# A change to a kernel

A Trainium2 kernel in raw Bass. Each change is traced through the code before it is run; then its result is given, and at the end why.

## The inputs

From the reference program:

~~~python
kernel_name = 'mk_adj_ffn_d1_adj_r2_e9e28b'
~~~

The reference program's inputs, by name, type and shape:

~~~text
x: float32 [4096, 128]
adj: int32 [4096, 4096]
L0_gnn_weight: float32 [256, 128]
L0_gnn_bias: float32 [128]
L0_ffn_Wr: float32 [128, 8]
L0_ffn_br: float32 [8]
L0_ffn_W1: float32 [8, 128, 256]
L0_ffn_b1: float32 [8, 256]
L0_ffn_W2: float32 [8, 256, 128]
L0_ffn_b2: float32 [8, 128]
L0_ffn_gamma: float32 [128]
L0_ffn_beta: float32 [128]
~~~

## The kernel

This version passes the check below.

~~~python
import math
from contextlib import ExitStack
import concourse.bass as bass
from concourse import mybir
from concourse.alu_op_type import AluOpType as ALU
F32 = mybir.dt.float32
F32R = mybir.dt.float32r
F16 = mybir.dt.float16
I32 = mybir.dt.int32
U32 = mybir.dt.uint32
ACT = mybir.ActivationFunctionType
AX = mybir.AxisListType
def gnn_moe_kernel(nc, x, adj, gnn_weight, gnn_bias, Wr, br, W1, b1, W2, b2, gamma, beta, out):
    P = 128
    Q, L = 4, 32
    N, D = x.shape
    E, _, F = W1.shape
    T = N // P
    QS = N // Q
    EPS = 1e-5
    CAPACITY = float(math.ceil(N * 1.25 / E))
    TOPK = 2
    NC = F // P
    HC = TOPK * NC
    TC = 4
    NF = T // TC
    FW = TC * P
    LAST = T - 1
    SLOTS = 8
    DW = 2 * D + 1
    FILL, WARM = 6, 22
    with ExitStack() as ctx:
        def sb(name, shape, dt=F32):
            return ctx.enter_context(nc.sbuf_tensor(name, shape, dt))
        def sem(name):
            return ctx.enter_context(nc.semaphore(name))
        adj_16 = [sb(f"adj_16_{s}", [P, Q, QS], F16) for s in range(SLOTS)]
        adj_t = [sb(f"adj_t{s}", [P, T // 2, P, 2], F16) for s in range(4)]
        y_parts = sb("y_parts", [P, T, DW], F16)
        x_res = sb("x_res", [P, T, D])
        xs = sb("xs", [P, T, D])
        xn_hi = sb("xn_hi", [P, T * P], F32R)
        xn_lo = sb("xn_lo", [P, T * P], F32R)
        w1_hi = sb("w1_hi", [P, TOPK * F], F32R)
        w1_lo = sb("w1_lo", [P, TOPK * F], F32R)
        b1_rows = sb("b1_rows", [E * NC, P])
        b1_all = sb("b1_all", [P, E * NC])
        wg = sb("wg", [P, 2, D])
        bg_all = sb("bg_all", [P, D])
        wr = sb("wr", [P, E])
        br_all = sb("br_all", [P, E])
        gamma_all = sb("gamma_all", [P, D])
        beta_all = sb("beta_all", [P, D])
        ident = sb("ident", [P, P])
        avg = sb("avg", [P, P])
        neg_half = sb("neg_half", [P, 8])
        eps_const = sb("eps_const", [P, 2])
        ones_col = sb("ones_col", [P, 1])
        col_sum = sb("col_sum", [P, NF])
        bn6 = sb("bn6", [P, T, 6])
        mv1 = sb("mv1", [P, T, 2])
        rstd1 = sb("rstd1", [P, T])
        bn6b = sb("bn6b", [P, 2, 6])
        mv2 = sb("mv2", [P, T, 2])
        var2 = sb("var2", [P, 1])
        rstd2 = sb("rstd2", [P, T])
        rdeg = sb("rdeg", [P, 2])
        scale_16 = sb("scale_16", [P, 1], F16)
        scale_32 = sb("scale_32", [P, 2])
        (LOGITS, NEG_MAX_1, EXP_1, SUM_1, INV_SUM, WEIGHTS_1, WR_MEAN, INV_LOAD, SCALED, NEG_MAX_2, EXP_2, SUM_2,
         WEIGHTS_2, TOP, NEG_MAX_3, EXP_3, SUM_3, SCALE, TOP_WEIGHTS, REST_SUM, WR_SUMS, WR_REST, UNREAD) = range(23)
        route = sb("route", [P, 23, E])
        top_idx = sb("top_idx", [P, 8], U32)
        b1_sel = sb("b1_sel", [P, TOPK, NC])
        b2_sel = sb("b2_sel", [P, D])
        was_16 = [adj_16[s][:, :, :].rearrange("p m s -> p (m s)").bitcast(F32) for s in range(SLOTS)]
        was_turned = [adj_t[s][:, :, :, :].rearrange("p b r e -> p (b r e)").bitcast(F32) for s in range(2)]
        w2_sel = was_16[5][:, 0:HC * D].rearrange("p (k d) -> p k d", k=HC)
        hid = [[was_turned[s][:, k * FW:(k + 1) * FW] for k in range(HC)] for s in range(2)]
        w1_all = was_16[0]
        w2_all = was_16[1].rearrange("p (k d) -> p k d", k=E * NC)
        b2_all = was_16[2][:, 0:E * D]
        x_turned = [xs[:, s * TC:(s + 1) * TC, :].rearrange("p t d -> p (t d)") for s in range(2)]
        w_squared = xs[:, 2 * TC, :]
        def slots(home, n, tiles):
            return [was_16[home][:, n * FW + s * tiles * D:n * FW + (s + 1) * tiles * D]
                    .rearrange("p (t d) -> p t d", t=tiles) for s in range(2)]
        skip, ysum, centred = slots(3, 0, TC), slots(3, 2, 2), slots(3, 3, 2)
        result = [slots(4, s, 2) for s in range(2)]
        bn6c = [sb(f"bn6c{h}", [P, 2, 6]) for h in range(2)]
        mv3 = [sb(f"mv3_{h}", [P, 2, 2]) for h in range(2)]
        var3 = [sb(f"var3_{h}", [P, 2]) for h in range(2)]
        rstd3 = [sb(f"rstd3_{h}", [P, 2]) for h in range(2)]
        bank = [ctx.enter_context(nc.psum_tensor(f"bank{i}", [P, 512], F32)) for i in range(8)]
        p_agg = [bank[s][:, 0:DW] for s in range(4)]
        p_wmean, p_wsq = bank[0][:, 0:2 * D], bank[1][:, 0:D]
        p_turn = [bank[4], bank[5]]
        p_col, p_logit, p_b1 = bank[7][:, 0:1], bank[7][:, 8:8 + E], bank[7][:, P:P + E * NC]
        p_y = [[bank[4 + 2 * s + h][:, 0:2 * P] for h in range(2)] for s in range(2)]
        def p_lin(t, part):
            g, j = t // TC, t % TC
            home = (bank[6], bank[7], bank[2], bank[3])[2 * (g % 2) + j // 2]
            c = (j % 2) * 2 * D + part * D
            return home[:, c:c + D]
        x_in = [sem(f"x_in{h}") for h in range(2)]
        wg_in = sem("wg_in")
        weights_in = sem("weights_in")
        consts_set = sem("consts_set")
        w1_in = sem("w1_in")
        w2_in = sem("w2_in")
        b2_in = sem("b2_in")
        adj_in = [[sem(f"adj_in{s}_{k}") for k in range(Q)] for s in range(SLOTS)]
        pool_step = sem("pool_step")
        wmean_done = sem("wmean_done")
        wc_done = sem("wc_done")
        wsq_done = sem("wsq_done")
        wsq_summed = sem("wsq_summed")
        wsq_max = sem("wsq_max")
        inv_rms = sem("inv_rms")
        scale_done = sem("scale_done")
        w_scaled = sem("w_scaled")
        scale_spread = sem("scale_spread")
        bn1_done = sem("bn1_done")
        stats1_done = sem("stats1_done")
        rstd1_done = sem("rstd1_done")
        xt_done = sem("xt_done")
        xt_copied = sem("xt_copied")
        lin_done = sem("lin_done")
        y_hi_done = sem("y_hi_done")
        y_lo_done = sem("y_lo_done")
        self_added = sem("self_added")
        bias_added = sem("bias_added")
        turned = sem("turned")
        agg_done = sem("agg_done")
        rdeg_done = sem("rdeg_done")
        hi_added = sem("hi_added")
        x2_done = sem("x2_done")
        bn2_done = sem("bn2_done")
        stats2_done = sem("stats2_done")
        var2_done = sem("var2_done")
        rstd2_done = sem("rstd2_done")
        norm2_done = sem("norm2_done")
        beta_added = sem("beta_added")
        xnt_done = sem("xnt_done")
        xnt_copied = sem("xnt_copied")
        xn_lo_done = sem("xn_lo_done")
        w1_ready = sem("w1_ready")
        b1_ready = sem("b1_ready")
        chain = sem("chain")
        col_summed = sem("col_summed")
        wr_scaled = sem("wr_scaled")
        b1_turned = sem("b1_turned")
        b1_kept = sem("b1_kept")
        logits_done = sem("logits_done")
        exp_asked = sem("exp_asked")
        exp_done = sem("exp_done")
        sel_done = sem("sel_done")
        hid_mm_done = sem("hid_mm_done")
        gelu_done = sem("gelu_done")
        y_mm_done = sem("y_mm_done")
        skip_done = sem("skip_done")
        ysum_done = sem("ysum_done")
        bn3_done = sem("bn3_done")
        stats3_done = sem("stats3_done")
        var3_done = sem("var3_done")
        rstd3_done = sem("rstd3_done")
        centred_done = sem("centred_done")
        result_done = sem("result_done")
        stored = [[sem(f"stored{s}_{h}") for h in range(2)] for s in range(2)]
        x_q = x.rearrange("(q h b a e) f -> h q a b (e f)", q=Q, h=2, a=L, e=2)
        out_t = out.rearrange("(q b a e) f -> b e q a f", q=Q, a=L, e=2)
        adj_v = adj.rearrange("(m b c e) (q s) -> b e q c m s", m=Q, c=L, e=2, q=Q)
        block = ctx.enter_context(nc.Block())
        def load_x(queue, h, q):
            queue.dma_start(x_res[L * q:L * q + L, h * T // 2:(h + 1) * T // 2, :], x_q[h, q]).then_inc(x_in[h], 16)
        @block.sync
        def _(sp):
            for h in range(2):
                for q in range(2):
                    load_x(sp, h, q)
            for dst, src in (
                    (bg_all[:, :], gnn_bias.partition_broadcast(P)),
                    (wr[:, :], Wr),
                    (br_all[:, :], br.partition_broadcast(P)),
                    (gamma_all[:, :], gamma.partition_broadcast(P)),
                    (beta_all[:, :], beta.partition_broadcast(P)),
                    (b1_rows[:, :], b1.rearrange("e (c f) -> (e c) f", c=NC))):
                sp.dma_start(dst, src).then_inc(weights_in, 16)
            for q in range(Q):
                sp.wait_ge(adj_in[LAST % SLOTS][q], 16 * (T // SLOTS))
            sp.wait_ge(turned, 4 * (T - SLOTS + 2))
            sp.dma_start(w1_all.rearrange("d (e f) -> d e f", e=E), W1.rearrange("e d f -> d e f"))\
              .then_inc(w1_in, 16)
            sp.dma_start(w2_all, W2.rearrange("e (c f) d -> f (e c) d", c=NC)).then_inc(w2_in, 16)
            sp.wait_ge(turned, 4 * (T - SLOTS + 3))
            sp.dma_start(b2_all, b2.rearrange("e d -> (e d)").partition_broadcast(P)).then_inc(b2_in, 16)
            for p in range(2 * NF):
                s, h = p // 2 % 2, p % 2
                for t in range(2):
                    sp.wait_ge(result_done, 2 * p + t + 1)
                    sp.dma_start(out_t[p, t], result[s][h][:, t, :]).then_inc(stored[s][h], 16)
            for s in range(2):
                for h in range(2):
                    sp.wait_ge(stored[s][h], 16 * NF)
        @block.scalar
        def _(act):
            act.dma_start(wg[:, :, :], gnn_weight.rearrange("(h f) o -> f h o", h=2)).then_inc(wg_in, 16)
            for h in range(2):
                for q in range(2, Q):
                    load_x(act, h, q)
            def copy_xt(g):
                act.wait_ge(xt_done, g + 1)
                if g >= 2:
                    act.wait_ge(lin_done, TC * (g - 1))
                act.activation(x_turned[g % 2], p_turn[g % 2][:, :], ACT.Copy).then_inc(xt_copied, 1)
            def high_y(g):
                act.wait_ge(rstd1_done, g + 1)
                for t in range(TC * g, TC * g + TC):
                    act.wait_ge(lin_done, t // 2 * 2 + 2)
                    act.activation(y_parts[:, t, 0:D], p_lin(t, 0), ACT.Copy, scale=rstd1[:, t:t + 1])\
                       .then_inc(y_hi_done, 1)
            def keep_high(g):
                act.wait_ge(xnt_done, TC * g + TC)
                act.activation(xn_hi[:, g * FW:(g + 1) * FW], p_turn[g % 2][:, :], ACT.Copy,
                               accum_out=col_sum[:, g:g + 1]).then_inc(xnt_copied, 1)
            copy_xt(0)
            for g in range(1, NF + 1):
                if g < NF:
                    copy_xt(g)
                high_y(g - 1)
            for g in range(NF - 1):
                keep_high(g)
            act.wait_ge(xnt_done, T)
            act.activation(xn_hi[:, (NF - 1) * FW:NF * FW], p_turn[(NF - 1) % 2][:, :], ACT.Copy).then_inc(xnt_copied, 1)
            act.wait_ge(exp_asked, 1)
            act.activation(route[:, EXP_1, :], route[:, LOGITS, :], ACT.Exp, bias=route[:, NEG_MAX_1, 0:1],
                           accum_out=route[:, SUM_1, 0:1]).then_inc(exp_done, 1)
            act.wait_ge(exp_asked, 2)
            act.activation(route[:, EXP_2, :], route[:, SCALED, :], ACT.Exp, bias=route[:, NEG_MAX_2, 0:1],
                           accum_out=route[:, SUM_2, 0:1]).then_inc(exp_done, 1)
            act.wait_ge(exp_asked, 3)
            act.activation(route[:, EXP_3, 0:TOPK], route[:, TOP, 0:TOPK], ACT.Exp, bias=route[:, NEG_MAX_3, 0:1],
                           accum_out=route[:, SUM_3, 0:1]).then_inc(exp_done, 1)
            act.activation(route[:, UNREAD, 0:1], neg_half[:, 0:1], ACT.Gelu)
            for f in range(NF):
                for k in range(HC):
                    if f == 0 and k % NC == 0:
                        act.wait_ge(b1_ready, k // NC + 1)
                    act.wait_ge(hid_mm_done, HC * f + k + 1)
                    if k == 0 and f >= 2:
                        act.wait_ge(y_mm_done, TC * f - TC)
                    act.activation(hid[f % 2][k], bank[k][:, :], ACT.Gelu,
                                   bias=b1_sel[:, k // NC, k % NC:k % NC + 1]).then_inc(gelu_done, 1)
        @block.gpsimd
        def _(pool):
            pool.memset(avg[:, :], 1.0 / P).then_inc(consts_set, 1)
            pool.memset(ident[:, :], 0.0).then_inc(pool_step, 1)
            pool.wait_ge(pool_step, 1)
            pool.affine_select(out=ident[:, :], in_=ident[:, :], compare_op=ALU.not_equal, fill=1.0, base=0,
                               pattern=[[-1, P]], channel_multiplier=1).then_inc(consts_set, 1)
            pool.memset(neg_half[:, :], -0.5).then_inc(consts_set, 1)
            pool.memset(eps_const[:, :], EPS).then_inc(consts_set, 1)
            pool.memset(ones_col[:, :], 1.0).then_inc(consts_set, 1)
            def load(i):
                s = i % SLOTS
                if i >= SLOTS:
                    pool.wait_ge(turned, 4 * (i - SLOTS) + 4)
                for q in (0, 2, 1, 3):
                    pool.dma_start(adj_16[s][L * q:L * q + L, :, :], adj_v[i // 2, i % 2, q]).then_inc(adj_in[s][q], 16)
            for i in range(4):
                load(i)
            pool.wait_ge(consts_set, 5)
            pool.wait_ge(wsq_max, 1)
            pool.tensor_tensor(scale_32[:, 1:2], scale_32[:, 0:1], neg_half[:, 0:1], ALU.pow).then_inc(inv_rms, 1)
            def first_deviations(g):
                r = rstd1[:, TC * g:TC * g + TC]
                pool.wait_ge(stats1_done, TC * g + TC)
                pool.tensor_scalar(r, mv1[:, TC * g:TC * g + TC, 1], EPS, None, ALU.add).then_inc(pool_step, 1)
                pool.wait_ge(pool_step, 2 + g)
                pool.tensor_tensor(r, r, neg_half[:, 0:TC], ALU.pow).then_inc(rstd1_done, 1)
            for g in range(2):
                first_deviations(g)
            pool.wait_ge(scale_done, 1)
            pool.tensor_copy(y_parts[:, :, 2 * D:DW], scale_16[:, :].unsqueeze(1).broadcast_to([P, T, 1]))\
                .then_inc(scale_spread, 1)
            for g in range(2, NF):
                first_deviations(g)
                if g % 2 == 0 or g == NF - 1:
                    load(3 + (g + 1) // 2)
            pool.wait_ge(weights_in, 16 * 6)
            for g in range(NF):
                pool.wait_ge(self_added, TC * g + TC)
                pool.tensor_tensor(x_res[:, TC * g:TC * g + TC, :], x_res[:, TC * g:TC * g + TC, :],
                                   bg_all[:, :].unsqueeze(1).broadcast_to([P, TC, D]), ALU.add).then_inc(bias_added, 1)
                if g == 2 or g == 4:
                    load(SLOTS + g // 2 - 1)
            def inverse_deviation(i):
                pool.wait_ge(stats2_done, i + 1)
                if i >= 1:
                    pool.wait_ge(rstd2_done, i)
                pool.tensor_tensor(var2[:, :], mv2[:, i, 1:2], eps_const[:, 0:1], ALU.add).then_inc(var2_done, 1)
                pool.wait_ge(var2_done, i + 1)
                pool.tensor_tensor(rstd2[:, i:i + 1], var2[:, :], neg_half[:, 0:1], ALU.pow).then_inc(rstd2_done, 1)
            def add_beta(i):
                pool.wait_ge(norm2_done, i + 1)
                pool.tensor_tensor(x_res[:, i, :], x_res[:, i, :], beta_all[:, :], ALU.add).then_inc(beta_added, 1)
            for i in range(T):
                inverse_deviation(i)
                if i + 2 + SLOTS < T:
                    load(i + 2 + SLOTS)
                if i >= 1:
                    add_beta(i - 1)
            add_beta(LAST)
            def skips(f):
                pool.tensor_tensor(skip[f % 2], xs[:, TC * f:TC * f + TC, :],
                                   b2_sel[:, :].unsqueeze(1).broadcast_to([P, TC, D]), ALU.add)\
                    .then_inc(skip_done, 1)
            def rstds(p, h):
                pool.wait_ge(stats3_done, 2 * p + 2)
                pool.tensor_tensor(var3[h][:, :], mv3[h][:, :, 1], eps_const[:, :], ALU.add).then_inc(var3_done, 1)
                pool.wait_ge(var3_done, p + 1)
                pool.tensor_tensor(rstd3[h][:, :], var3[h][:, :], neg_half[:, 0:2], ALU.pow)\
                    .then_inc(rstd3_done, 1)
            pool.wait_ge(sel_done, 1)
            skips(0)
            skips(1)
            for f in range(NF):
                for h in range(2):
                    rstds(2 * f + h, h)
                if f + 2 < NF:
                    pool.wait_ge(ysum_done, 2 * f + 2)
                    skips(f + 2)
        @block.vector
        def _(dve):
            def stats1(g):
                for t in range(TC * g, TC * g + TC):
                    dve.bn_stats(bn6[:, t, :], x_res[:, t, :]).then_inc(bn1_done, 1)
                for t in range(TC * g, TC * g + TC):
                    dve.wait_ge(bn1_done, t + 1)
                    dve.bn_aggr(mv1[:, t, :], bn6[:, t, :]).then_inc(stats1_done, 1)
            dve.wait_ge(wmean_done, 1)
            dve.tensor_tensor(wg[:, :, :].rearrange("p h o -> p (h o)"), wg[:, :, :].rearrange("p h o -> p (h o)"),
                              p_wmean, ALU.subtract).then_inc(wc_done, 1)
            dve.wait_ge(wc_done, 1)
            dve.tensor_tensor(w_squared, wg[:, 0, :], wg[:, 0, :], ALU.mult).then_inc(wsq_done, 1)
            dve.wait_ge(x_in[0], 16 * Q)
            stats1(0)
            dve.wait_ge(wsq_summed, 1)
            dve.reduce_max(scale_32[:, 0:1], p_wsq, AX.X).then_inc(chain, 1)
            dve.wait_ge(chain, 1)
            dve.tensor_scalar(scale_32[:, 0:1], scale_32[:, 0:1], 1e-30, None, ALU.add).then_inc(wsq_max, 1)
            stats1(1)
            dve.wait_ge(inv_rms, 1)
            dve.tensor_scalar(scale_32[:, 1:2], scale_32[:, 1:2], 312.5, 60000.0, ALU.mult, ALU.min).then_inc(chain, 1)
            dve.wait_ge(chain, 2)
            dve.tensor_scalar(scale_16[:, :], scale_32[:, 1:2], 6.2e-5, None, ALU.max).then_inc(scale_done, 1)
            dve.wait_ge(scale_done, 1)
            dve.tensor_copy(scale_32[:, 0:1], scale_16[:, :]).then_inc(chain, 1)
            dve.wait_ge(chain, 3)
            dve.tensor_scalar(wg[:, 0, :], wg[:, 0, :], scale_32[:, 0:1], None, ALU.mult).then_inc(w_scaled, 1)
            for g in range(2, NF):
                if g == NF // 2:
                    dve.wait_ge(x_in[1], 16 * Q)
                stats1(g)
            def turn(i, m):
                if m == 0:
                    for q in range(Q):
                        dve.wait_ge(adj_in[i % SLOTS][q], 16 * (i // SLOTS + 1))
                if i >= 4:
                    dve.wait_ge(agg_done, i - 3)
                dve.transpose(
                    adj_t[i % 4][:, :, m * L:m * L + L, :].rearrange("p b r e -> p b (r e)").bitcast(U32),
                    adj_16[i % SLOTS][:, m, :].bitcast(U32)).then_inc(turned, 1)
            def own_and_low_y(g):
                dve.wait_ge(rstd1_done, g + 1)
                for t in range(TC * g, TC * g + TC):
                    dve.wait_ge(y_hi_done, t // 2 * 2 + 2)
                    dve.scalar_tensor_tensor(y_parts[:, t, D:2 * D], p_lin(t, 0), rstd1[:, t:t + 1],
                                             y_parts[:, t, 0:D], ALU.mult, ALU.subtract).then_inc(y_lo_done, 1)
                    dve.scalar_tensor_tensor(x_res[:, t, :], p_lin(t, 1), rstd1[:, t:t + 1], x_res[:, t, :],
                                             ALU.mult, ALU.add).then_inc(self_added, 1)
            for g in range(NF):
                own_and_low_y(g)
                for m in range(2):
                    turn(g // 2, 2 * (g % 2) + m)
            def add_high(i):
                dve.wait_ge(agg_done, i + 1)
                dve.reciprocal(rdeg[:, i % 2:i % 2 + 1], p_agg[i % 4][:, 2 * D:DW]).then_inc(rdeg_done, 1)
                dve.wait_ge(bias_added, i // TC + 1)
                dve.wait_ge(rdeg_done, i + 1)
                dve.scalar_tensor_tensor(x_res[:, i, :], p_agg[i % 4][:, 0:D], rdeg[:, i % 2:i % 2 + 1],
                                         x_res[:, i, :], ALU.mult, ALU.add).then_inc(hi_added, 1)
            def add_low(i):
                dve.wait_ge(hi_added, i + 1)
                dve.scalar_tensor_tensor(x_res[:, i, :], p_agg[i % 4][:, D:2 * D], rdeg[:, i % 2:i % 2 + 1],
                                         x_res[:, i, :], ALU.mult, ALU.add).then_inc(x2_done, 1)
            def stats2(i):
                dve.wait_ge(x2_done, i + 1)
                if i >= 2:
                    dve.wait_ge(stats2_done, i - 1)
                dve.bn_stats(bn6b[:, i % 2, :], x_res[:, i, :]).then_inc(bn2_done, 1)
            def aggregate_stats(i):
                dve.wait_ge(bn2_done, i + 1)
                dve.bn_aggr(mv2[:, i, :], bn6b[:, i % 2, :]).then_inc(stats2_done, 1)
            def normalise(i):
                dve.wait_ge(rstd2_done, i + 1)
                dve.wait_ge(stats2_done, i + 1)
                dve.tensor_scalar(xs[:, i, :], x_res[:, i, :], mv2[:, i, 0:1], rstd2[:, i:i + 1],
                                  ALU.subtract, ALU.mult).then_inc(norm2_done, 1)
            def low_part(g):
                dve.wait_ge(xnt_copied, g + 1)
                dve.tensor_tensor(xn_lo[:, g * FW:(g + 1) * FW], p_turn[g % 2][:, :],
                                  xn_hi[:, g * FW:(g + 1) * FW].bitcast(F32), ALU.subtract).then_inc(xn_lo_done, 1)
            for i in range(2, T + 2):
                if TC <= i < T:
                    turn(i, 0)
                    turn(i, 1)
                add_high(i - 2)
                if TC <= i < T:
                    turn(i, 2)
                    turn(i, 3)
                add_low(i - 2)
                stats2(i - 2)
                if i >= 3:
                    normalise(i - 3)
                aggregate_stats(i - 2)
                if i == 7:
                    dve.wait_ge(b1_turned, 1)
                    dve.tensor_copy(b1_all[:, :], p_b1).then_inc(b1_kept, 1)
                if i >= 10 and i % TC == 2 and i < T:
                    low_part(i // TC - 2)
                if i == 20:
                    dve.wait_ge(weights_in, 16 * 6)
                    dve.tensor_scalar(route[:, WR_MEAN, :], wr[:, :], float(P) / N, None, ALU.mult).then_inc(chain, 1)
            normalise(LAST)
            links = [4]
            def link(ins):
                links[0] += 1
                ins.then_inc(chain, 1)
                dve.wait_ge(chain, links[0])
            def row(i, n=E):
                return route[:, i, 0:n]
            dve.wait_ge(chain, 4)
            dve.wait_ge(xnt_copied, NF - 1)
            link(dve.reduce_sum(row(REST_SUM, 1), col_sum[:, 0:NF - 1], AX.X))
            link(dve.tensor_scalar(row(WR_REST), row(WR_MEAN), row(REST_SUM, 1), None, ALU.mult))
            dve.wait_ge(col_summed, 1)
            dve.scalar_tensor_tensor(row(WR_SUMS), row(WR_MEAN), p_col, row(WR_REST), ALU.mult, ALU.add).then_inc(wr_scaled, 1)
            low_part(NF - 2)
            dve.wait_ge(logits_done, 1)
            link(dve.tensor_tensor(row(LOGITS), p_logit, br_all[:, :], ALU.add))
            dve.reduce_max(row(NEG_MAX_1, 1), row(LOGITS), AX.X, negate=True).then_inc(exp_asked, 1)
            low_part(NF - 1)
            dve.wait_ge(exp_done, 1)
            link(dve.reciprocal(row(INV_SUM, 1), row(SUM_1, 1)))
            link(dve.tensor_scalar(row(WEIGHTS_1), row(EXP_1), row(INV_SUM, 1), None, ALU.mult))
            link(dve.reciprocal(row(INV_LOAD), row(WEIGHTS_1)))
            link(dve.tensor_scalar(row(SCALE), row(INV_LOAD), CAPACITY / N, 1.0, ALU.mult, ALU.min))
            link(dve.tensor_tensor(row(SCALED), row(WEIGHTS_1), row(SCALE), ALU.mult))
            dve.reduce_max(row(NEG_MAX_2, 1), row(SCALED), AX.X, negate=True).then_inc(exp_asked, 1)
            dve.wait_ge(exp_done, 2)
            link(dve.reciprocal(row(INV_SUM, 1), row(SUM_2, 1)))
            link(dve.tensor_scalar(row(WEIGHTS_2), row(EXP_2), row(INV_SUM, 1), None, ALU.mult))
            link(dve.max(row(TOP), row(WEIGHTS_2)))
            link(dve.max_index(top_idx[:, :], row(TOP), row(WEIGHTS_2)))
            dve.tensor_scalar(row(NEG_MAX_3, 1), row(TOP, 1), -1.0, None, ALU.mult).then_inc(exp_asked, 1)
            dve.wait_ge(w1_in, 16)
            dve.wait_ge(b1_kept, 1)
            chosen = []
            for k in range(TOPK):
                chosen.append(dve.value_load(top_idx[0:1, k:k + 1], min_val=0, max_val=E - 1))
                dve.tensor_copy(w1_hi[:, k * F:k * F + F], w1_all[:, bass.ds(chosen[k] * F, F)]).then_inc(w1_ready, 1)
                dve.tensor_copy(b1_sel[:, k, :], b1_all[:, bass.ds(chosen[k] * NC, NC)]).then_inc(b1_ready, 1)
                dve.wait_ge(w1_ready, 2 * k + 1)
                dve.tensor_tensor(w1_lo[:, k * F:k * F + F], w1_all[:, bass.ds(chosen[k] * F, F)],
                                  w1_hi[:, k * F:k * F + F].bitcast(F32), ALU.subtract).then_inc(w1_ready, 1)
            dve.wait_ge(exp_done, 3)
            link(dve.reciprocal(row(INV_SUM, 1), row(SUM_3, 1)))
            link(dve.tensor_scalar(row(TOP_WEIGHTS, TOPK), row(EXP_3, TOPK), row(INV_SUM, 1), None, ALU.mult))
            dve.wait_ge(w2_in, 16)
            for k in range(TOPK):
                dve.tensor_scalar(w2_sel[:, NC * k:NC * k + NC, :], w2_all[:, bass.ds(chosen[k] * NC, NC), :],
                                  route[:, TOP_WEIGHTS, k:k + 1], None, ALU.mult)
            dve.wait_ge(b2_in, 16)
            link(dve.tensor_scalar(b2_sel[:, :], b2_all[:, bass.ds(chosen[0] * D, D)], route[:, TOP_WEIGHTS, 0:1], None,
                                   ALU.mult))
            dve.scalar_tensor_tensor(b2_sel[:, :], b2_all[:, bass.ds(chosen[1] * D, D)], route[:, TOP_WEIGHTS, 1:2],
                                     b2_sel[:, :], ALU.mult, ALU.add).then_inc(sel_done, 1)
            def add_up(f, h):
                dve.wait_ge(y_mm_done, f * TC + 2 * h + 2)
                dve.wait_ge(skip_done, f + 1)
                dve.tensor_tensor(ysum[h], p_y[f % 2][h].rearrange("p (t d) -> p t d", t=2),
                                  skip[f % 2][:, 2 * h:2 * h + 2, :], ALU.add).then_inc(ysum_done, 1)
            def statistics(f, h):
                dve.wait_ge(ysum_done, f * 2 + h + 1)
                for t in range(2):
                    dve.bn_stats(bn6c[h][:, t, :], ysum[h][:, t, :]).then_inc(bn3_done, 1)
            def centre(f, h):
                for t in range(2):
                    dve.bn_aggr(mv3[h][:, t, :], bn6c[h][:, t, :]).then_inc(stats3_done, 1)
                dve.wait_ge(stats3_done, f * 4 + 2 * h + 2)
                for t in range(2):
                    dve.scalar_tensor_tensor(centred[h][:, t, :], ysum[h][:, t, :], mv3[h][:, t, 0:1],
                                             gamma_all[:, :], ALU.subtract, ALU.mult).then_inc(centred_done, 1)
            def emit(f, h, t):
                dve.wait_ge(rstd3_done, f * 2 + h + 1)
                dve.wait_ge(centred_done, f * 4 + 2 * h + 2)
                if f >= 2:
                    dve.wait_ge(stored[f % 2][h], f // 2 * 32)
                dve.scalar_tensor_tensor(result[f % 2][h][:, t, :], centred[h][:, t, :], rstd3[h][:, t:t + 1],
                                         x_res[:, f * TC + 2 * h + t, :], ALU.mult, ALU.add).then_inc(result_done, 1)
            dve.wait_ge(beta_added, T)
            for f in range(NF):
                for h in range(2):
                    before = (f, 0) if h == 1 else (f - 1, 1)
                    add_up(f, h)
                    statistics(f, h)
                    if f >= 1 or h == 1:
                        emit(*before, 0)
                    dve.wait_ge(bn3_done, f * 4 + 2 * h + 2)
                    if f >= 1 or h == 1:
                        emit(*before, 1)
                    centre(f, h)
            emit(NF - 1, 1, 0)
            emit(NF - 1, 1, 1)
        @block.tensor
        def _(pe):
            pe.wait_ge(wg_in, 16)
            pe.wait_ge(consts_set, 5)
            pe.matmul(p_wmean, avg[:, :], wg[:, :, :].rearrange("p h o -> p (h o)"), start=True, stop=True)\
              .then_inc(wmean_done, 1)
            def turn_x(g):
                if g % (NF // 2) == 0:
                    pe.wait_ge(x_in[g // (NF // 2)], 16 * Q)
                if g >= 2:
                    pe.wait_ge(xt_copied, g - 1)
                for j in range(TC):
                    mm = pe.transpose(p_turn[g % 2][:, j * P:j * P + P], x_res[:, TC * g + j, :], ident[:, :])
                mm.then_inc(xt_done, 1)
            def linear(g):
                pe.wait_ge(xt_copied, g + 1)
                if g >= 2:
                    pe.wait_ge(self_added, TC * (g - 1))
                for j in range(TC):
                    t = TC * g + j
                    home = (bank[6], bank[7], bank[2], bank[3])[2 * (g % 2) + j // 2]
                    pe.matmul(home[:, (j % 2) * 2 * D:(j % 2 + 1) * 2 * D], x_turned[g % 2][:, j * P:j * P + P],
                              wg[:, :, :].rearrange("p h o -> p (h o)"), start=True, stop=True).then_inc(lin_done, 1)
            turn_x(0)
            pe.wait_ge(wsq_done, 1)
            pe.matmul(p_wsq, avg[:, :], w_squared, start=True, stop=True).then_inc(wsq_summed, 1)
            turn_x(1)
            pe.wait_ge(w_scaled, 1)
            for g in range(NF):
                linear(g)
                if g + 2 < NF:
                    turn_x(g + 2)
            def aggregate(i):
                pe.wait_ge(turned, 4 * i + 4)
                if i >= 4:
                    pe.wait_ge(x2_done, i - 3)
                for t in range(T):
                    mm = pe.matmul(p_agg[i % 4], adj_t[i % 4][:, t // 2, :, t % 2], y_parts[:, t, :],
                                   start=(t == 0), stop=(t == T - 1))
                mm.then_inc(agg_done, 1)
            def turn_xn(i):
                pe.wait_ge(norm2_done, i + 1)
                g, j = i // TC, i % TC
                if g >= 2 and j == 0:
                    pe.wait_ge(xn_lo_done, g - 1)
                pe.transpose(p_turn[g % 2][:, j * P:j * P + P], xs[:, i, :], ident[:, :]).then_inc(xnt_done, 1)
            def sum_up_last():
                for j in range(TC):
                    pe.wait_ge(norm2_done, T - TC + j + 1)
                    mm = pe.matmul(p_col, xs[:, T - TC + j, :], ones_col[:, :], start=(j == 0), stop=(j == TC - 1))
                mm.then_inc(col_summed, 1)
            def keep_busy(products):
                for i in range(products):
                    pe.matmul(bank[0][:, 0:2 * P], y_parts[:, i, 0:P], y_parts[:, i, 0:2 * P], start=True, stop=True)
            pe.wait_ge(y_lo_done, T)
            pe.wait_ge(self_added, T)
            pe.wait_ge(scale_spread, 1)
            for i in range(T):
                aggregate(i)
                if i == 1:
                    pe.wait_ge(weights_in, 16 * 6)
                    pe.transpose(p_b1, b1_rows[:, :], ident[0:E * NC, 0:E * NC]).then_inc(b1_turned, 1)
                if i >= 4:
                    turn_xn(i - 4)
            for i in range(T - 4, T - 1):
                turn_xn(i)
            keep_busy(FILL)
            sum_up_last()
            turn_xn(LAST)
            pe.wait_ge(wr_scaled, 1)
            pe.matmul(p_logit, avg[:, :], route[:, WR_SUMS, :], start=True, stop=True).then_inc(logits_done, 1)
            keep_busy(WARM)
            def hidden(f, j):
                pe.wait_ge(xn_lo_done, f + 1)
                for k in range(j * NC, j * NC + NC):
                    if f == 0 and k % NC == 0:
                        pe.wait_ge(w1_ready, 2 * j + 2)
                    if f >= 1:
                        pe.wait_ge(gelu_done, HC * f - HC + k + 1)
                    ks, cols = slice(k * P, k * P + P), slice(f * FW, (f + 1) * FW)
                    pe.matmul(bank[k][:, :], w1_hi[:, ks], xn_hi[:, cols], start=True, stop=False)
                    pe.matmul(bank[k][:, :], w1_hi[:, ks], xn_lo[:, cols], start=False, stop=False)
                    pe.matmul(bank[k][:, :], w1_lo[:, ks], xn_hi[:, cols], start=False, stop=True)\
                        .then_inc(hid_mm_done, 1)
            def combine(f, h):
                s = f % 2
                if f >= 2:
                    pe.wait_ge(ysum_done, f * 2 + (h - 3))
                pe.wait_ge(gelu_done, HC * f + HC)
                for t in range(2 * h, 2 * h + 2):
                    for k in range(HC):
                        mm = pe.matmul(p_y[s][h][:, t % 2 * P:t % 2 * P + P], hid[s][k][:, t * P:t * P + P],
                                       w2_sel[:, k, :], start=(k == 0), stop=(k == HC - 1))
                    mm.then_inc(y_mm_done, 1)
            for j in range(TOPK):
                hidden(0, j)
            hidden(1, 0)
            hidden(1, 1)
            pe.wait_ge(sel_done, 1)
            combine(0, 0)
            combine(0, 1)
            for f in range(1, NF - 1):
                for h in range(2):
                    hidden(f + 1, h)
                    combine(f, h)
            combine(NF - 1, 0)
            combine(NF - 1, 1)
_INS = ['x', 'adj', 'L0_gnn_weight', 'L0_gnn_bias', 'L0_ffn_Wr', 'L0_ffn_br', 'L0_ffn_W1', 'L0_ffn_b1',
        'L0_ffn_W2', 'L0_ffn_b2', 'L0_ffn_gamma', 'L0_ffn_beta']
_OUTS = [((4096, 128), 'float32')]
def kernel(**inputs):
    import numpy as _np
    import concourse.bacc as _bacc
    from concourse import mybir as _mybir
    from concourse.bass_utils import run_bass_kernel_spmd as _run
    nc = _bacc.Bacc("TRN2", target_bir_lowering=False, num_devices=1, dynamic_dma_scratch_size=8192)
    arrays, args = {}, []
    for name in _INS:
        a = _np.ascontiguousarray(inputs[name])
        arrays[f"in_{name}_dram"] = a
        args.append(nc.dram_tensor(f"in_{name}_dram", a.shape, _mybir.dt.from_np(a.dtype), kind="ExternalInput").ap())
    for i, (shape, dtype) in enumerate(_OUTS):
        dt = _mybir.dt.from_np(_np.dtype(dtype))
        args.append(nc.dram_tensor(f"out_{i}_dram", shape, dt, kind="ExternalOutput").ap())
    gnn_moe_kernel(nc, *args)
    r = _run(nc, [arrays], core_ids=[0])
    return r.results[0]["out_0_dram"]
~~~

## The check

Each version is built for the chip and then run in the instruction-level simulator with its race detector on. The run must end, and the outputs must be finite and agree with the reference within bounds. A version can fail by a data race, a semaphore race, a deadlock, NaN or inf, wrong values, a read of memory that it has not written, or a refusal by the build. The simulator fills memory that was never written with NaN and refuses most reads of bytes that still belong to an earlier tile. The race detector takes semaphore waits and drains, with what follows from them, as order. Queue order serves between TensorE's matmuls and transposes, except in the row-tile case below; on another engine it does not order a compute instruction's write after an earlier compute instruction's read, whatever the distance. It also counts as data races, when nothing orders them, two engines on one PSUM bank and 32-partition quadrant, reads included; two matmuls from different row tiles of one tiling mode into one bank and quadrant; and two Pool instructions in which different Q7 cores both read or both write the same 16 partitions, the cores being counted from each operand's start partition. A wait on an engine's compute instruction covers its earlier compute instructions. Most reads of SBUF or PSUM bytes last written under another tensor's name are refused, padding included.

## Change 1, to the kernel above

~~~diff
--- before.py
+++ after.py
@@ -97,6 +97,8 @@
         p_turn = [bank[4], bank[5]]
         p_col, p_logit, p_b1 = bank[7][:, 0:1], bank[7][:, 8:8 + E], bank[7][:, P:P + E * NC]
         p_y = [[bank[4 + 2 * s + h][:, 0:2 * P] for h in range(2)] for s in range(2)]
+        def p_y_tile(t):
+            return bank[0][:, 0:P] if t == LAST else p_y[t // TC % 2][t % TC // 2][:, t % 2 * P:t % 2 * P + P]
         def p_lin(t, part):
             g, j = t // TC, t % TC
             home = (bank[6], bank[7], bank[2], bank[3])[2 * (g % 2) + j // 2]
@@ -166,6 +168,8 @@
         rstd3_done = sem("rstd3_done")
         centred_done = sem("centred_done")
         result_done = sem("result_done")
+        scaled_3 = sem("scaled_3")
+        pool_result_done = sem("pool_result_done")
         stored = [[sem(f"stored{s}_{h}") for h in range(2)] for s in range(2)]
         x_q = x.rearrange("(q h b a e) f -> h q a b (e f)", q=Q, h=2, a=L, e=2)
         out_t = out.rearrange("(q b a e) f -> b e q a f", q=Q, a=L, e=2)
@@ -173,6 +177,9 @@
         block = ctx.enter_context(nc.Block())
         def load_x(queue, h, q):
             queue.dma_start(x_res[L * q:L * q + L, h * T // 2:(h + 1) * T // 2, :], x_q[h, q]).then_inc(x_in[h], 16)
+        def store(queue, p, t):
+            s, h = p // 2 % 2, p % 2
+            queue.dma_start(out_t[p, t], result[s][h][:, t, :]).then_inc(stored[s][h], 16)
         @block.sync
         def _(sp):
             for h in range(2):
@@ -194,11 +201,16 @@
             sp.dma_start(w2_all, W2.rearrange("e (c f) d -> f (e c) d", c=NC)).then_inc(w2_in, 16)
             sp.wait_ge(turned, 4 * (T - SLOTS + 3))
             sp.dma_start(b2_all, b2.rearrange("e d -> (e d)").partition_broadcast(P)).then_inc(b2_in, 16)
-            for p in range(2 * NF):
-                s, h = p // 2 % 2, p % 2
+            for p in range(2 * NF - 3):
                 for t in range(2):
                     sp.wait_ge(result_done, 2 * p + t + 1)
-                    sp.dma_start(out_t[p, t], result[s][h][:, t, :]).then_inc(stored[s][h], 16)
+                    store(sp, p, t)
+            for t in range(2):
+                sp.wait_ge(pool_result_done, t + 1)
+                store(sp, 2 * NF - 3, t)
+            for p in range(2 * NF - 2, 2 * NF):
+                sp.wait_ge(result_done, 2 * p - 1)
+                store(sp, p, 0)
             for s in range(2):
                 for h in range(2):
                     sp.wait_ge(stored[s][h], 16 * NF)
@@ -251,6 +263,16 @@
                         act.wait_ge(y_mm_done, TC * f - TC)
                     act.activation(hid[f % 2][k], bank[k][:, :], ACT.Gelu,
                                    bias=b1_sel[:, k // NC, k % NC:k % NC + 1]).then_inc(gelu_done, 1)
+            f = NF - 2
+            act.wait_ge(rstd3_done, 2 * NF - 2)
+            act.wait_ge(centred_done, TC * NF - TC)
+            act.wait_ge(stored[f % 2][1], f // 2 * 32)
+            for t in range(2):
+                act.activation(result[f % 2][1][:, t, :], centred[1][:, t, :], ACT.Copy, scale=rstd3[1][:, t:t + 1])\
+                   .then_inc(scaled_3, 1)
+            for p in range(2 * NF - 2, 2 * NF):
+                act.wait_ge(result_done, 2 * p)
+                store(act, p, 1)
         @block.gpsimd
         def _(pool):
             pool.memset(avg[:, :], 1.0 / P).then_inc(consts_set, 1)
@@ -324,12 +346,25 @@
             pool.wait_ge(sel_done, 1)
             skips(0)
             skips(1)
-            for f in range(NF):
+            for f in range(NF - 1):
                 for h in range(2):
                     rstds(2 * f + h, h)
                 if f + 2 < NF:
                     pool.wait_ge(ysum_done, 2 * f + 2)
                     skips(f + 2)
+            f = NF - 2
+            for t in range(2):
+                pool.wait_ge(scaled_3, t + 1)
+                pool.tensor_tensor(result[f % 2][1][:, t, :], result[f % 2][1][:, t, :], x_res[:, f * TC + 2 + t, :],
+                                   ALU.add).then_inc(pool_result_done, 1)
+            rstds(2 * NF - 2, 0)
+            for t in range(2):
+                pool.wait_ge(stats3_done, TC * NF - 1 + t)
+                pool.tensor_tensor(var3[1][:, t:t + 1], mv3[1][:, t, 1:2], eps_const[:, 0:1], ALU.add)\
+                    .then_inc(var3_done, 1)
+                pool.wait_ge(var3_done, 2 * NF + t)
+                pool.tensor_tensor(rstd3[1][:, t:t + 1], var3[1][:, t:t + 1], neg_half[:, 0:1], ALU.pow)\
+                    .then_inc(rstd3_done, 1)
         @block.vector
         def _(dve):
             def stats1(g):
@@ -512,17 +547,42 @@
             dve.wait_ge(beta_added, T)
             for f in range(NF):
                 for h in range(2):
+                    if (f, h) == (NF - 1, 1):
+                        break
                     before = (f, 0) if h == 1 else (f - 1, 1)
+                    ours = (f, h) not in ((0, 0), (NF - 1, 0))
                     add_up(f, h)
                     statistics(f, h)
-                    if f >= 1 or h == 1:
+                    if ours:
                         emit(*before, 0)
                     dve.wait_ge(bn3_done, f * 4 + 2 * h + 2)
-                    if f >= 1 or h == 1:
+                    if ours:
                         emit(*before, 1)
                     centre(f, h)
-            emit(NF - 1, 1, 0)
-            emit(NF - 1, 1, 1)
+            f = NF - 1
+            for t in range(2):
+                dve.wait_ge(y_mm_done, TC * f + 3 + t)
+                dve.tensor_tensor(ysum[1][:, t, :], p_y_tile(TC * f + 2 + t), skip[f % 2][:, 2 + t, :],
+                                  ALU.add).then_inc(ysum_done, 1)
+                dve.wait_ge(ysum_done, 2 * NF + t)
+                dve.bn_stats(bn6c[1][:, t, :], ysum[1][:, t, :]).then_inc(bn3_done, 1)
+                if t == 1:
+                    emit(f, 0, 0)
+                dve.wait_ge(bn3_done, TC * f + 3 + t)
+                dve.bn_aggr(mv3[1][:, t, :], bn6c[1][:, t, :]).then_inc(stats3_done, 1)
+                if t == 0:
+                    dve.wait_ge(scaled_3, 2)
+                else:
+                    emit(f, 0, 1)
+                dve.wait_ge(stats3_done, TC * f + 3 + t)
+                dve.scalar_tensor_tensor(centred[1][:, t, :], ysum[1][:, t, :], mv3[1][:, t, 0:1], gamma_all[:, :],
+                                         ALU.subtract, ALU.mult).then_inc(centred_done, 1)
+            for t in range(2):
+                dve.wait_ge(rstd3_done, 2 * NF + t)
+                dve.wait_ge(centred_done, TC * f + 3 + t)
+                dve.wait_ge(stored[f % 2][1], f // 2 * 32)
+                dve.scalar_tensor_tensor(result[f % 2][1][:, t, :], centred[1][:, t, :], rstd3[1][:, t:t + 1],
+                                         x_res[:, f * TC + 2 + t, :], ALU.mult, ALU.add).then_inc(result_done, 1)
         @block.tensor
         def _(pe):
             pe.wait_ge(wg_in, 16)
@@ -614,7 +674,7 @@
                 pe.wait_ge(gelu_done, HC * f + HC)
                 for t in range(2 * h, 2 * h + 2):
                     for k in range(HC):
-                        mm = pe.matmul(p_y[s][h][:, t % 2 * P:t % 2 * P + P], hid[s][k][:, t * P:t * P + P],
+                        mm = pe.matmul(p_y_tile(TC * f + t), hid[s][k][:, t * P:t * P + P],
                                        w2_sel[:, k, :], start=(k == 0), stop=(k == HC - 1))
                     mm.then_inc(y_mm_done, 1)
             for j in range(TOPK):
~~~

### Trace

1. The diff, in order.
 - `p_y_tile(t)`: tile 31 goes to `bank[0][:, 0:P]`, others keep their old place.
 - New semaphores `scaled_3` and `pool_result_done`; helper `store`.
 - Sync: pairs 0..12 as before, pair 13 on `pool_result_done`, then tile 0 of pairs 14 and 15.
 - Scalar: scales pair 13 from `centred[1]` and `rstd3[1]` into `result[0][1]`, then stores tile 1 of pairs 14 and 15.
 - Pool: `rstds` for pairs 0..13, residual add for pair 13, `rstds(14, 0)`, then per-tile `var3[1]` and `rstd3[1]`.
 - Vector: no emit of pair 13; pair 15 runs tile by tile over `ysum[1]`, `bn6c[1]`, `mv3[1]` and `centred[1]`.
 - TensorE: `combine` writes through `p_y_tile`.

2. Sizes: T=32, TC=4, NF=8, P=D=128. `dve.max` over a row of E gives 8 values, and `w1_all` has 4*1024/2 = 2048 fp32 columns for E*F, so E=8, F=256, NC=2, HC=4. Pair p is (f, h) with p=2f+h.

3. Do the result counts agree? Vector emits pairs 0..12, giving `result_done` 26; Sync's last loop wait is 2*12+1+1=26. `emit(7,0,0)` and `emit(7,0,1)` give 27 and 28, and the last loop gives 29 and 30. Sync waits for 2*14-1=27 and 29, Scalar for 28 and 30. Every tile is stored once, and each `stored` semaphore gets 4*2*16=128, which is the final wait `16 * NF`. Scalar's reuse wait on `stored[0][1]` is 6//2*32=96, met by pairs 1, 5 and 9 exactly. Vector's 96 on `stored[1][1]` is met by pairs 3, 7 and 11. No later store of these can start before Scalar's wait or the first of Vector's.

4. The other counts. Pairs 0..14 leave `ysum_done` 15, `bn3_done` 30, `stats3_done` 30 and `centred_done` 30. The last section raises these to 16/17, 31/32, 31/32 and 31/32; its waits are `2 * NF + t` = 16/17 and `TC * f + 3 + t` = 31/32. `rstd3_done` is 14 after pair 13, 15 after `rstds(14, 0)`, then 16/17. `var3_done` is 15 after pair 14, and the new waits are 16/17. Deadlock check: Pool's wait for `scaled_3` needs Scalar, which needs all gelus, `rstd3_done` 14 and `centred_done` 28. All of these come from work before Pool's wait, so no cycle appears.

5. Is bank 0 free for tile 31? Its last content is hidden block k=0 of f=7, read by a Gelu. `pe.wait_ge(gelu_done, HC * f + HC)` is 32, the last gelu, before either `combine(7, h)`. Tile 30 stays in bank 7, and Vector reads it after `y_mm_done` 31 while TensorE fills bank 0. Vector reads bank 0 after 32. The split avoids a bank conflict, and the first matmul of tile 31 has `start=True`.

6. Operands: Pool reads `result`, `x_res`, `mv3` and constants, all SBUF. Scalar's Copy takes a `[P, 1]` scale. The in-place Pool add has equal input and output partitions, and `scaled_3` 1 and 2 order each tile after Scalar's write. `pool_result_done` then gates the store.

7. Does `ysum[1]` get overwritten before `centre(6, 1)` has read it? Queue order does not serve on Vector, but `statistics(7, 0)` waits for `ysum_done` 15, whose instruction follows that read and so covers it. `bn6c[1]` has the same cover. `centred[1]` is also read by Scalar; `dve.wait_ge(scaled_3, 2)` precedes its tile-0 rewrite. Pool's rewrite of `rstd3[1]` likewise follows its own wait for `scaled_3` 2. The Pool reuse of `var3[1]` follows `var3_done` 15, which covers the pow of pair 13.

8. What orders the rewrite of `mv3[1]` after Pool's read? `rstds(13, 1)` runs `pool.tensor_tensor(var3[h][:, :], mv3[h][:, :, 1], eps_const[:, :], ALU.add)` once `stats3_done` is 28. Vector rewrites that tensor in the tail: `dve.bn_aggr(mv3[1][:, t, :], bn6c[1][:, t, :])` with t=0. In the kernel before the change, `emit(6, 1, ...)` waited for `rstd3_done` 6*2+1+1=14 during (7,0). Now `ours` is false for (7,0), so that wait is gone.

9. Other routes from Pool's pair 13 to that write. Vector's last `rstd3_done` wait before it is `emit(6, 0, 1)`, value 13, which covers only pair 12. The `skip_done` 8 in `add_up(7, 0)` follows Pool's pair 11. The waits after it are `y_mm_done` 30, `ysum_done` 15, `bn3_done` 30, `stats3_done` 30, `y_mm_done` 31, `ysum_done` 16 and `bn3_done` 31. All but the `y_mm_done` ones are Vector's own.

10. Could `y_mm_done` 31 bring Pool's progress through TensorE? `combine(7, 1)` waits for `ysum_done` 12 and `gelu_done` 32. Scalar's gelus of f=7 wait for matmuls and `y_mm_done` 24; Scalar's `rstd3_done` 14 wait comes after all gelus. Neither path includes Pool's pair 13. Sync's stores of pairs 0..12 depend on `rstd3_done` up to 13 only.

11. The `scaled_3` wait would carry the order, since Scalar waited for `rstd3_done` 14 first, but it stands after the t=0 `bn_aggr`. It protects the t=1 aggregation only. Pool reads column 1 of both tiles and Vector writes both columns of tile 0, so the bytes overlap. The Trainium skill's architecture page says engines run in parallel and synchronise only through semaphores, so elapsed time gives no order.

12. Weighing: counts, bank 0 and stores close. The unordered pair on `mv3[1][:, 0, 1]`, Pool read of pair 13 against Vector write for pair 15, exists on every schedule as a missing edge. Values would probably still be right, since Pool is likely to finish much earlier, but a race detector that finds neither a semaphore wait nor a drain to order the two should report it. A data race is forecast.

Verdict before the run: it fails with a data race (chance of passing: 6 in 100).

### Result

The version failed with a data race.

~~~text
RaceCondition: Single-core race (core 0)
WRITE(mv3_1) without proper synchronization with prior op READ(mv3_1) which is Pool instruction #296, but this WRITE is only synchronized with Pool instructions through #295.
Prior Instruction I-848 :  PL TensorTensor wait:S[stats3_done]>=28 out=[dt.float32@var3_1_set:[[2, 128], [1, 2]]] in=[dt.float32@mv3_1_set+1:[[4, 128], [2, 2]], dt.float32@eps_const_set:[[2, 128], [1, 2]]] op=AluOpType.add  update:S[var3_done]++1
Current Instruction I-2357 : DVE BNStatsAggregate wait:S[bn3_done]>=31 out=[dt.float32@mv3_1_set:[[4, 128], [1, 2]]] in=[dt.float32@bn6c1_set:[[12, 128], [1, 6]]]  update:S[stats3_done]++1
~~~

## Trying a fix

Steps 8 and 11 found this: Pool #296 (I-848) reads `mv3_1` for pair 13, and DVE I-2357, at `bn3_done` 31, is the t=0 `bn_aggr`. The existing `scaled_3` 2 wait carries the missing order, so it belongs before that write.

~~~diff
--- before.py
+++ after.py
@@ -569,9 +569,9 @@
                 if t == 1:
                     emit(f, 0, 0)
+                else:
+                    dve.wait_ge(scaled_3, 2)
                 dve.wait_ge(bn3_done, TC * f + 3 + t)
                 dve.bn_aggr(mv3[1][:, t, :], bn6c[1][:, t, :]).then_inc(stats3_done, 1)
-                if t == 0:
-                    dve.wait_ge(scaled_3, 2)
-                else:
+                if t == 1:
                     emit(f, 0, 1)
                 dve.wait_ge(stats3_done, TC * f + 3 + t)
~~~

Scalar waits for `rstd3_done` 14 before scaling, and Pool's pow behind that count follows `var3_done` 14, hence the read. The moved wait still precedes the `centred[1]` rewrite. Scalar needs only `centred_done` 28, `stored[0][1]` 96 and finished gelus, none of them behind the new wait, so no cycle appears. No count changes. The remaining risk is a second race hidden by the first; the other reused buffers recount as covered. Chance of passing: 93 in 100.

The patched version passed the check.

The run confirms that moving the `scaled_3` wait ahead of the t=0 `bn_aggr` cures the fault; the patched version was not run on a chip. It orders slightly more than needed: that aggregation can no longer overlap Scalar's two scalings. A wait for `rstd3_done` 14 there would do. "Scalar needs only" omits `rstd3_done` 14, although the forecast names it earlier. The pass showed no second race.

## Why change 1 failed

The deciding rule is in the check's text: only semaphore waits and drains, with what follows from them, order a write after another engine's read. Before the change, the wait in `emit(6, 1, 0)` protected the buffer. The Trainium skill's architecture page gives the same ground, so a chip is exposed too: a late Pool read could take pair 15's variance for pair 13. How often is not run.

The trace in hindsight. Step 8 decided it by finding the `rstd3_done` 14 wait lost with the emit; steps 9 to 11 ruled out the other routes.

One slip: step 9 puts `y_mm_done` 30 among the waits after `skip_done` 8, but `add_up` waits for `y_mm_done` 30 first and `skip_done` 8 second. That changes nothing, since neither carries Pool's pair 13.

The pass of the patched version settles, for the simulator, the doubts closed in steps 3 to 7: the counts, bank 0 for tile 31, the in-place Pool add and the reuse of `ysum[1]`, `bn6c[1]`, `centred[1]`, `rstd3[1]` and `var3[1]`.

To carry over. When a change moves a buffer's consumer to another engine and drops the old consumer's wait, check which other reuses that wait protected, here `mv3[1]`, and that its replacement stands before the first rewrite.
